# A change to a kernel

A Trainium2 kernel in Tile for eight cores. Each change is traced through the code before it is run; then its result is given, and at the end why.

## The inputs

From the reference program:

~~~python
kernel_name = 'mk_conv_preact_d4_conv_nchw16_r2_52a106'
~~~

The reference program's inputs, by name, type and shape, before any split over the cores:

~~~text
x: bfloat16 [8, 16, 64, 64]
L0_conv_W: bfloat16 [4, 4, 48, 48, 3, 3]
L0_conv_b: bfloat16 [4, 4, 48]
L1_conv_weight: bfloat16 [16, 16, 3, 3]
L2_conv_base_weight: bfloat16 [16, 16, 9, 9]
L2_conv_spline_weight: bfloat16 [16, 16, 9, 9, 8]
L2_conv_spline_scaler: bfloat16 [16, 16, 9, 9]
L2_conv_bias_weight: bfloat16 [16]
L3_conv_combinator: bfloat16 [16, 144]
L3_conv_bias: bfloat16 [16]
~~~

## The kernel

This version passes the check below.

~~~python
import ml_dtypes
import numpy as np
import concourse.bass as bass
import concourse.tile as tile
from concourse import mybir
from concourse.libnrt import PhysicalAddress
from concourse.replica_groups import get_dma_mask_from_physical, logical_to_physical_core_id
from concourse.kernels.custom_comms.mesh import tile_mesh_allgather_device
AF = mybir.ActivationFunctionType
ALU = mybir.AluOpType
F32 = mybir.dt.float32
BF = mybir.dt.bfloat16
F16 = mybir.dt.float16
PSUM = bass.MemoryType.PSUM
RIGHT, UP, DOWN = 0, 1, 2
GROUPS = {
    (0, 0): (DOWN, RIGHT), (0, 1): (DOWN, UP, RIGHT), (0, 2): (DOWN, UP, RIGHT), (0, 3): (UP, RIGHT),
    (1, 0): (DOWN, RIGHT), (1, 1): (DOWN, UP, RIGHT), (1, 2): (DOWN, UP, RIGHT), (1, 3): (UP, RIGHT),
    (2, 0): (DOWN, RIGHT), (2, 1): (DOWN, UP, RIGHT), (2, 2): (DOWN, UP, RIGHT), (2, 3): (UP, RIGHT),
    (3, 0): (DOWN,), (3, 1): (DOWN,), (3, 2): (DOWN,), (3, 3): (RIGHT,),
}
BASE = 12
RAWW = 168
NP = 27
SW = 68
def krows(c, r):
    return 64 if c == 0 else 128
def packed(c, r):
    return c == 0 or r == 3
def parity_q(c, r):
    return (c + r + 1) % 2 == 1
def nmask(deltas, force0=()):
    m = np.zeros((128, 4), np.float32)
    for q, d in enumerate(deltas):
        for n in (-1, 0, 1, 2):
            for ys in range(2):
                ok = d is not None and 0 <= n + d + ys <= 2 and (q, n) not in force0
                m[q * 32 + ys * 16:q * 32 + ys * 16 + 16, 2 - n] = float(ok)
    return m
def input_shard_spec():
    return {"x": (("core_a", "core_b", "hbm"), None, None, None)}
def kernel(tc, ins, outs):
    nc = tc.nc
    out = outs[0]
    bfn = ml_dtypes.bfloat16
    def const(arr, name, dt=np.float32):
        return nc.inline_tensor(np.ascontiguousarray(arr.astype(dt)), name=name)
    pi = np.arange(128)
    fconst = np.zeros((128, 280), np.float32)
    fconst[:, 0:128] = (pi[:, None] // 16 == pi[None, :] % 16 // 2) / 8192.0
    fconst[:, 128:256] = (pi[:, None] % 16 // 2 == pi[None, :] % 16 // 2) / 8192.0
    for p in range(128):
        for G in range(2):
            s = 4 * G + p // 32
            fconst[p, 256 + G] = 5.5 - (s + 2)
            v = abs(5.5 - (s + 2))
            fconst[p, 276 + G] = -max(2 - v, 0.0) ** 3
            fconst[p, 278 + G] = -max(1 - v, 0.0) ** 3
    fconst[:, 259] = fconst[:, 277] - 4 * fconst[:, 279]
    fconst[:, 260:264] = nmask([0, 2, 0, 2])
    fconst[:, 264:268] = nmask([0, 0, 2, 2])
    fconst[:, 268:272] = nmask([0, -1, 0, 1], {(3, 0), (3, -1), (3, 2)})
    fconst[:, 272:276] = nmask([0, 0, 0, 0])
    bc = np.zeros((128, 576), np.float32)
    bc[:, 0:128] = np.eye(128)
    for q in range(4):
        for p in range(32):
            bc[q * 32 + p, 128 + np.arange(4) * 32 + p] = 1.0
    for p in range(128):
        bc[p, 448 + p // 16 % 2 * 64 + p % 16 * 4 + p // 32] = 1.0
    bc[0, 256:272] = 1.0
    bc[1, 272:288] = 1.0
    bc[0, 288:352] = -1e30
    bc[1, 352:416] = -1e30
    with (
        tc.tile_pool(name="s", bufs=1) as sp,
        tc.tile_pool(name="w", bufs=2) as wp,
        tc.tile_pool(name="stg", bufs=4) as stg,
        tc.manual_schedule(),
    ):
        cb = sp.tile([128, 576], BF, name="cb")
        cf = sp.tile([128, 280], F32, name="cf")
        xs = sp.tile([128, 512], BF, name="xs")
        xE = sp.tile([128, 8, 64], BF, name="xE")
        xQ = sp.tile([64, 32, 64], BF, name="xQ")
        bsrc = sp.tile([50, 16], BF, name="bsrc")
        raw = sp.tile([128, NP, RAWW], BF, name="raw")
        raw1 = sp.tile([128, RAWW], BF, name="raw1")
        raw3 = sp.tile([128, 48 * 6], BF, name="raw3")
        swt = sp.tile([128, 2, 9, 9, 8], BF, name="swt")
        sct = sp.tile([128, 2, 9, 9], BF, name="sct")
        bwt = sp.tile([128, 2, 9, 9], BF, name="bwt")
        raw2 = sp.tile([128, 3, RAWW], BF, name="raw2")
        warm = sp.tile([128, 1], F32, name="warm")
        expo = sp.tile([128, 1], F32, name="expo")
        x_in = ins["x"]
        xr = x_in[0].rearrange("c (t y) w -> y c t w", y=2)
        Wrow = ins["L0_conv_W"].rearrange("c r (h o) i a b -> (c r h o) (i a b)", h=1)
        def rep8(ap):
            return bass.AP(ap.tensor, ap.offset, [[0, 8]] + [list(a) for a in ap.ap])
        def wload(q, j, delta, p0, p1, eng=nc.sync):
            d0 = BASE - 3 * delta
            eng.dma_start(out=raw[32 * q:32 * q + 32, p0:p1, d0:d0 + 144],
                              in_=Wrow[32 * p0:32 * p1, j * 144:j * 144 + 144].rearrange("(p k) f -> k p f", k=32))
        nc.vector.memset(expo[:], -0.5)
        wz = sp.tile([128, 512], BF, name="wz")
        nc.vector.memset(wz[:], 0.0)
        nc.vector.memset(raw[0:64, 0:6, 0:16], 0.0)
        nc.vector.memset(raw[0:64, 0:6, 150:RAWW], 0.0)
        nc.vector.memset(xQ[:, 0:32:31], 0.0)
        cfd = const(fconst, "cff")
        def cload(eng, p0, p1):
            eng.dma_start(out=cf[:, p0:p1], in_=cfd[:, p0:p1])
        def cbload(eng, p0, p1):
            eng.dma_start(out=cb[:, p0:p1], in_=cbd[:, p0:p1])
        cbd = const(bc, "cbf", bfn)
        nc.sync.dma_start(out=xs[:], in_=x_in[0].rearrange("c (a y) w -> (c a) (y w)", a=8))
        cload(nc.sync, 0, 128)
        nc.scalar.activation(warm[:], expo[:], AF.Silu)
        wload(0, 0, 0, 0, 6)
        wload(1, 0, 2, 0, 6)
        nc.scalar.dma_start(out=xQ[16:32, 0:32], in_=xr[0])
        nc.scalar.dma_start(out=xQ[32:48, 0:32], in_=xr[1])
        cload(nc.sync, 256, 280)
        nc.sync.dma_start(out=xQ[0:16, 1:32], in_=xr[1, :, 0:31])
        nc.sync.dma_start(out=xQ[48:64, 0:31], in_=xr[0, :, 1:32])
        cbload(nc.gpsimd, 0, 128)
        nc.gpsimd.dma_start(out=bsrc[0:48], in_=ins["L0_conv_b"].rearrange("c r (g o) -> (c r g) o", g=3))
        cbload(nc.sync, 128, 576)
        nc.gpsimd.memset(raw[:, 6:NP, 0:16], 0.0)
        nc.gpsimd.memset(raw[:, 6:NP, 150:RAWW], 0.0)
        nc.gpsimd.memset(raw3[:], 0.0)
        nc.gpsimd.memset(raw1[:], 0.0)
        nc.gpsimd.memset(raw2[:], 0.0)
        for c in range(1, 4):
            p0, p1 = 6 * c, 6 * c + 6
            wload(0, 0, 0, p0, p1)
            wload(1, 1, -1, p0, p1)
            wload(2, 2, 0, p0, p1)
            wload(3, 1, 1, p0, p1)
            if c == 1:
                nc.sync.dma_start(out=swt[:].rearrange("p a b c d -> p (a b c d)"),
                                  in_=ins["L2_conv_spline_weight"].rearrange("o (i j) k n s -> (o i) (j k n s)", j=2))
                nc.sync.dma_start(out=sct[:].rearrange("p a b c -> p (a b c)"),
                                  in_=ins["L2_conv_spline_scaler"].rearrange("o (i j) k n -> (o i) (j k n)", j=2))
            if c == 2:
                for q, j, delta in ((0, 0, 0), (1, 1, 0), (2, 0, 2), (3, 1, 2)):
                    d0 = BASE - 3 * delta
                    nc.sync.dma_start(
                        out=raw[32 * q:32 * q + 32, 24:27, d0:d0 + 144],
                        in_=ins["L0_conv_W"][1:4, 3, 0:32].rearrange("c o i a b -> o c (i a b)")[:, :, j * 144:j * 144 + 144])
        nc.sync.dma_start(out=bwt[:].rearrange("p a b c -> p (a b c)"),
                          in_=ins["L2_conv_base_weight"].rearrange("o (i j) k n -> (o i) (j k n)", j=2))
        nc.sync.dma_start(out=bsrc[48:49], in_=ins["L2_conv_bias_weight"].rearrange("(a o) -> a o", a=1))
        nc.sync.dma_start(out=bsrc[49:50], in_=ins["L3_conv_bias"].rearrange("(a o) -> a o", a=1))
        nc.sync.dma_start(out=raw1[:, BASE:BASE + 144], in_=rep8(ins["L1_conv_weight"].rearrange("o i a b -> o (i a b)")))
        nc.sync.dma_start(out=raw3[:, 96:240], in_=rep8(ins["L3_conv_combinator"][:, :]))
        cload(nc.sync, 128, 256)
        xv = x_in[0].rearrange("c (h t y) w -> h y c t w", h=4, y=2)
        for h in range(4):
            for y in range(2):
                nc.sync.dma_start(out=xE[h * 32 + y * 16:h * 32 + y * 16 + 16], in_=xv[h, y])
        ident = cb[:, 0:128]
        repl = cb[:, 128:256]
        edgeE = cb[:, 256:288]
        edgeTop = cb[:, 288:352]
        edgeBot = cb[:, 352:416]
        gmat = cf[:, 128:256]
        perm = cb[:, 448:576]
        slab = {}
        def make_slab(c, r):
            s = sp.tile([128, 34, SW], BF, name=f"slab{c}{r}", tag=f"slab{0 if c == 3 and r < 2 else c}{r}")
            slab[c, r] = s
            k = krows(c, r)
            nc.vector.memset(s[0:k, :, 1:67:65], 0.0)
            nc.vector.memset(s[0:k, 0:2, 2:66], 0.0)
            nc.vector.memset(s[0:k, 32:34, 2:66], 0.0)
            if r == 0 and c > 0:
                nc.gpsimd.memset(s[64:96].rearrange("p a b -> p (a b)").bitcast(mybir.dt.uint32), 0)
        T = sp.tile([128, 3, 2, 2 * NP, 32], BF, name="T")
        def zbuild(k, p0, p1, moff, ns=(-1, 0, 1, 2), act=True):
            z = wp.tile([128, 4, 3, 6, 32], BF, name="z", bufs=2)
            def turn(n):
                a = raw[0:k, p0, BASE + 3 * n:BASE + 3 * n + 1]
                nc.vector.transpose(z[0:k, 2 - n, :, 0:p1 - p0].rearrange("p k a b -> p a k b"),
                                    bass.AP(a.tensor, a.offset, [a.ap[0], [RAWW, p1 - p0], [1, 3], [3, 2], [9, 16]]))
            def move(n):
                rd, yo = (0, 0 - n) if n < 1 else (1, 2 - n)
                dst = T[0:k, :, rd, 2 * p0:2 * p1, 16 * yo:16 * yo + 16]
                src = z[0:k, 2 - n, :, 0:p1 - p0].rearrange("p k a (b c) -> p k (a b) c", b=2)
                mask = cf[0:k, moff + 2 - n:moff + 3 - n]
                if act and n % 2:
                    nc.gpsimd.tensor_scalar(dst, src, mask, None, op0=ALU.mult)
                elif act is True:
                    nc.scalar.activation(dst, src, AF.Copy, scale=mask)
                else:
                    nc.vector.tensor_scalar(dst, src, mask, None, op0=ALU.mult)
            return [(lambda n=n: turn(n), lambda n=n: move(n)) for n in ns]
        def wblock(c, r, g, rd, kx):
            k = krows(c, r)
            it = 2 * (23 + c) + g if (c > 0 and r == 3) else c * 12 + r * 3 + g
            return T[0:k, kx, rd, it]
        def none():
            pass
        def build_e(name, src, base, st_u, st_kx, st_ci, on_pool=False):
            z = sp.tile([128, 4, 3, 32], BF, name="ze" + name)
            t = sp.tile([128, 3, 3, 32], BF, name="te" + name)
            def zero():
                nc.gpsimd.memset(t[:].rearrange("p a b c -> p (a b c)").bitcast(mybir.dt.uint32), 0)
            def turn(bi, yo, n):
                a = src[:, base + n * st_u:base + n * st_u + 1]
                nc.vector.transpose(z[:, 2 - n], bass.AP(a.tensor, a.offset, [a.ap[0], [st_kx, 3], [st_u, 2], [st_ci, 16]]))
            def move(bi, yo, n):
                dst, src_z, mask = t[:, bi, :, 16 * yo:16 * yo + 16], z[:, 2 - n, :, 0:16], cf[:, 274 - n:275 - n]
                if on_pool:
                    nc.gpsimd.tensor_scalar(dst, src_z, mask, None, op0=ALU.mult)
                else:
                    nc.scalar.activation(dst, src_z, AF.Copy, scale=mask)
            blocks = ((0, 0, -1), (1, 0, 1), (1, 1, 0), (2, 1, 2))
            return t, zero, [(lambda i=i: [turn(*b) for b in blocks[i:i + 2]], lambda i=i: [move(*b) for b in blocks[i:i + 2]]) for i in (0, 2)]
        def warm_pe(bank, n):
            for i in range(n):
                nc.tensor.matmul(bank[:, 0:512], wz[:, 0:128], wz[:], start=True, stop=True, skip_group_check=True)
        def residual_stats(name, add, x, parts=None):
            sts = []
            for i in range(2):
                st = sp.tile([128, 2], F32, name=f"st{name}{i}")
                p = slice(256 * i, 256 * i + 256)
                add(i, p, st[:, 0:1])
                if i == 0:
                    nc.scalar.activation(junk2[:, p], x[:, p], AF.Square, accum_out=st[:, 1:2])
                else:
                    nc.vector.scalar_tensor_tensor(junk[:, p], x[:, p], 1.0, x[:, p], op0=ALU.mult, op1=ALU.mult, accum_out=st[:, 1:2])
                sts.append(st)
                if parts is not None:
                    hi, lo = parts
                    nc.vector.tensor_copy(hi[:, p], x[:, p])
                    nc.vector.tensor_tensor(lo[:, p], x[:, p], hi[:, p], op=ALU.subtract)
            return sts
        def gn_start(gp, mat):
            nc.tensor.matmul(gp, mat, epsc[:], start=True, stop=False, skip_group_check=True)
            return gp
        def gn_stats(gp, mat, sts, bank=None, fills=(0, 0)):
            for i, st in enumerate(sts):
                if bank is not None:
                    warm_pe(bank, fills[i])
                nc.tensor.matmul(gp, mat, st[:], start=False, stop=i == len(sts) - 1, skip_group_check=True)
        def gn_rstd(gp, name, mid=()):
            nv = sp.tile([128, 1], F32, name="nv" + name)
            mean = sp.tile([128, 1], F32, name="mean" + name)
            nc.vector.tensor_scalar(nv[:], gp[:, 0:1], gp[:, 0:1], gp[:, 1:2], op0=ALU.mult, op1=ALU.subtract)
            rstd = sp.tile([128, 1], F32, name="rstd" + name)
            nc.vector.tensor_scalar(nv[:], nv[:], -1.0, 1e-5, op0=ALU.mult, op1=ALU.max)
            nc.gpsimd.tensor_tensor(rstd[:], nv[:], expo[:], op=ALU.pow)
            nc.vector.tensor_copy(mean[:], gp[:, 0:1])
            for f in mid:
                f()
            return rstd, mean
        junk = sp.tile([128, 512], BF, name="junk")
        junk2 = sp.tile([128, 512], BF, name="junk2")
        epsc = sp.tile([128, 2], F32, name="epsc")
        nc.vector.memset(epsc[:, 0:1], 0.0)
        nc.vector.memset(epsc[:, 1:2], 1e-5 * 512)
        with (
            tc.tile_pool(name="ps", bufs=5, space=PSUM) as pp,
            tc.tile_pool(name="psx", bufs=2, space=PSUM) as px,
            tc.tile_pool(name="ps1", bufs=1, space=PSUM) as pq,
        ):
            st0 = sp.tile([128, 2], F32, name="st0")
            for cr in ((0, 0), (0, 1), (0, 2), (1, 0)):
                make_slab(*cr)
            nc.vector.tensor_scalar(junk[:], xs[:], 1.0, 0.0, op0=ALU.mult, op1=ALU.add, accum_out=st0[:, 0:1])
            nc.scalar.activation(junk2[:], xs[:], AF.Square, accum_out=st0[:, 1:2])
            small = pq.tile([128, 512], F32, name="small")
            wbank = pp.tile([128, 512], F32, name="bank")
            warm_pe(wbank, 6)
            gp = gn_start(small[:, 0:2], cf[:, 0:128])
            gn_stats(gp, cf[:, 0:128], [st0])
            warm_pe(wbank, 4)
            zA = zbuild(64, 0, 2, 260, (-1, 0), False)
            rstd0, mean0 = gn_rstd(gp, "0")
            for k in range(2):
                for zf in zA:
                    zf[k]()
            brep = sp.tile([48, 8, 16], BF, name="brep")
            nc.vector.tensor_copy(brep[:], bsrc[0:48].unsqueeze(1).to_broadcast([48, 8, 16]))
            bps = small[:, 16:64]
            nc.tensor.matmul(bps, brep[:].rearrange("p a b -> p (a b)"), ident[0:48, 0:48], start=True, stop=True)
            warm_pe(wbank, 3)
            nb0 = sp.tile([128, 1], F32, name="nb0")
            nc.vector.scalar_tensor_tensor(nb0[:], mean0[:, 0:1], -1.0, rstd0[:], op0=ALU.mult, op1=ALU.mult)
            s00 = slab[0, 0]
            def norm(eng, p, a, b):
                dst, src, sc, bi = s00[p, 1 + a:1 + b, 2:66], xQ[p, a:b], rstd0[p], nb0[p]
                if eng is nc.scalar:
                    eng.activation(dst, src, AF.Identity, scale=sc, bias=bi)
                else:
                    eng.tensor_scalar(dst, src, sc, bi, op0=ALU.mult, op1=ALU.add)
            norm(nc.scalar, slice(0, 64), 1, 11)
            norm(nc.gpsimd, slice(0, 48), 31, 32)
            norm(nc.vector, slice(0, 64), 0, 1)
            nc.vector.memset(s00[0:16, 1:2, 2:66], 0.0)
            norm(nc.vector, slice(0, 64), 11, 31)
            bias = sp.tile([128, 48], F32, name="bias")
            nc.vector.tensor_copy(bias[:], bps)
            zB = zbuild(64, 2, 6, 260, (-1, 0), "mixed")
            for k in range(2):
                for zf in zB:
                    zf[k]()
            bcell = sp.tile([128, 48], F32, name="bcell")
            def read_idx(c, r, rd):
                return (1 if parity_q(c, r) else 0) + rd
            V, P, A, D = nc.vector, nc.gpsimd, nc.scalar, nc.sync
            def targets(c, r, g):
                if g == UP:
                    d = (c + 1, r - 1)
                    base = 2 if parity_q(*d) else 1
                    return [(d, 1, base, (V, V, V, V)), (d, 3, base - 1, (P, P, V, V))]
                d = (c + 1, r) if g == RIGHT else (c, r + 1)
                if d[0] == 0:
                    return [(d, 0, 1, (V, V, V, V)), (d, 1, 0, (A, A, V, V) if r == 0 else (A, V, V, V))]
                e = (P, V, P, V) if (c, r, g) == (0, 0, RIGHT) else (V, V, A, P) if c == 3 else (D, D, D, D) if g == RIGHT and (c, r) not in ((1, 3), (2, 2), (2, 3)) else (V, V, V, V)
                if d[1] == 3:
                    q = 0 if g == RIGHT else 1
                    return [(d, q, 1, (V, V, V, V) if c == 3 else e), (d, q + 2, 0, (A, P, A, P) if c == 3 else (P, P, V, V) if e[0] is V else e)]
                return [(d, 0 if g == RIGHT else 2, 1, e)]
            def place(c, r, g, src, p0, n, ch, half=None):
                for d, q, base, engs in targets(c, r, g):
                    eng = engs[ch]
                    if half is not None:
                        eng = (((V, V, V, V), (V, V, V, A)) if q < 3 and d[1] < 3 else ((V, V, V, V), (V, V, V, V)) if q < 3 else ((V, P, V, P), (V, A, P, A)))[half][ch]
                    lo = max(base + p0, 0)
                    hi = min(base + p0 + n, 34)
                    sk = lo - base - p0
                    dst, val = slab[d][32 * q:32 * q + 32, lo:hi, 2:66], src[:, sk:sk + hi - lo]
                    if eng is D and n == 8:
                        continue
                    if eng is D:
                        eng.dma_start(out=dst, in_=val)
                    elif eng is A:
                        eng.copy(dst, val)
                    else:
                        eng.tensor_copy(dst, val)
            fin = [None]
            rstage = [sp.tile([128, 8, SW], BF, name=f"rstage{i}") for i in range(4)]
            def slabs_a():
                for q in range(3):
                    p = slice(32 * q, 32 * q + 32)
                    nc.vector.tensor_copy(bcell[p, 0:16], bias[p, 0:48].rearrange("p (c g) -> p g c", g=3)[:, (DOWN, UP, RIGHT)[q]])
                for cr in ((0, 3), (1, 1)):
                    make_slab(*cr)
                for t in rstage:
                    nc.vector.memset(t[:, :, 0:2], 0.0)
                    nc.vector.memset(t[:, :, 66:68], 0.0)
            def slabs_b():
                for cr in ((1, 2), (1, 3)):
                    make_slab(*cr)
            def rounds(c, r, g, split=False):
                k, X = krows(c, r), slab[c, r]
                outq = not parity_q(c, r)
                last = (c, r) == (3, 3)
                halves = ((0, 4), (4, 8)) if split else ((0, 8),)
                banks = [small, px.tile([128, 256], F32, name="xbank")] if last else [pp.tile([128, 512], F32, name="bank") for _ in halves]
                bank = banks[0]
                steps = [(rd, kx) for rd in range(1 if packed(c, r) else 2) for kx in range(3)]
                it = c * 12 + r * 3 + g
                rowwise = any(e[0] is D for *_, e in targets(c, r, g))
                if not last:
                    if rowwise:
                        full = rstage[0]
                        rstage.append(rstage.pop(0))
                        s = full[:, :, 2:66]
                    else:
                        s = stg.tile([128, 8, 64], BF, name="stage", bufs=6)[:]
                if outq:
                    nc.tensor.matmul(bank[0:32, 0:64], edgeE[0:k], edgeTop[0:k], start=True, stop=False, skip_group_check=True)
                for (a, b), bk in zip(halves, banks):
                    for st, (rd, kx) in enumerate(steps):
                        for q in range(4):
                            i = read_idx(c, r, rd) + 8 * q
                            nc.tensor.matmul(bk[32 * q:32 * q + 32, 0:64 * (b - a)], wblock(c, r, g, rd, kx), X[0:k, i + a:i + b, 1 + kx:65 + kx],
                                             start=(st == 0 and not (outq and q == 0 and a == 0)), stop=(st == len(steps) - 1), skip_group_check=True)
                if last:
                    fin[:] = banks
                    return
                for (a, b), bk in zip(halves, banks):
                    nc.scalar.activation(s[:, a:b], bk[:, 0:64 * (b - a)].rearrange("p (a b) -> p a b", b=64), AF.Relu, bias=bias[:, it:it + 1])
                    if rowwise:
                        for d, q, base, engs in targets(c, r, g):
                            if engs[0] is D:
                                for k in range(4):
                                    D.dma_start(out=slab[d][32 * q:32 * q + 32, base + 8 * k:base + 8 * k + 8].rearrange("p i w -> p (i w)"),
                                                in_=full[32 * k:32 * k + 32].rearrange("p i w -> p (i w)"))
                    for q in range(4):
                        place(c, r, g, s[32 * q:32 * q + 32, a:b], 8 * q + a, b - a, q, a // 4 if split else None)
            def extras(c, r):
                k, X = krows(c, r), slab[c, r]
                gs = [g for g in (DOWN, UP, RIGHT) if g in GROUPS[c, r]]
                bank = px.tile([128, 256], F32, name="xbank")[:, 0:64]
                steps = [(rd, kx) for rd in range(1 if packed(c, r) else 2) for kx in range(3)]
                for g in gs:
                    q = (DOWN, UP, RIGHT).index(g)
                    nc.tensor.matmul(bank[32 * q:32 * q + 32], edgeE[0:k], edgeBot[0:k], start=True, stop=False, skip_group_check=True)
                for st, (rd, kx) in enumerate(steps):
                    for g in gs:
                        q = (DOWN, UP, RIGHT).index(g)
                        i = read_idx(c, r, rd) + 32
                        nc.tensor.matmul(bank[32 * q:32 * q + 32], wblock(c, r, g, rd, kx), X[0:k, i:i + 1, 1 + kx:65 + kx],
                                         start=False, stop=(st == len(steps) - 1), skip_group_check=True)
                s = stg.tile([128, 1, 64], BF, name="xstage", bufs=6)
                qs = [(DOWN, UP, RIGHT).index(g) for g in gs]
                if len(gs) == 3:
                    nc.scalar.activation(s[0:96, 0], bank[0:96], AF.Relu, bias=bcell[0:96, c * 4 + r:c * 4 + r + 1])
                else:
                    for q in qs:
                        nc.scalar.activation(s[32 * q:32 * q + 32, 0], bank[32 * q:32 * q + 32], AF.Relu, bias=bcell[32 * q:32 * q + 32, c * 4 + r:c * 4 + r + 1])
                for g, q in zip(gs, qs):
                    place(c, r, g, s[32 * q:32 * q + 32], 32, 1, 3)
            xb = sp.tile([128, 512], F32, name="xb")
            negb = sp.tile([128, 1], F32, name="negb")
            b23 = sp.tile([128, 2], F32, name="b23")
            b2, b3 = b23[:, 0:1], b23[:, 1:2]
            brow = sp.tile([50, 2, 8, 16], BF, name="brow")
            def late_rows():
                nc.vector.tensor_copy(brow[:, 0], bsrc[:].unsqueeze(1).to_broadcast([50, 8, 16]))
                nc.vector.tensor_copy(brow[:, 1].rearrange("p a b -> p (a b)").rearrange("p (y o h) -> p y o h", y=2, h=4), bsrc[:].unsqueeze(1).unsqueeze(3).to_broadcast([50, 2, 16, 4]))
            def late_sum():
                for i, b in ((0, b2), (1, b3)):
                    nc.tensor.matmul(small[:, 64 + i:65 + i], brow[:, i].rearrange("p a b -> p (a b)"), ident[0:50, 48 + i:49 + i], start=True, stop=True, skip_group_check=True)
                nc.vector.tensor_copy(b23[:], small[:, 64:66])
            def x_plus_bias():
                nc.vector.tensor_scalar(xb[:], xE[:].rearrange("p a b -> p (a b)"), bias[:, 45:46], None, op0=ALU.add)
                nc.vector.tensor_scalar(negb[:], bias[:, 45:46], -1.0, None, op0=ALU.mult)
            swp = sp.tile([128, 2, 9, 9, 8], F32, name="swp")
            red = sp.tile([128, 9, 2, 9], F32, name="red")
            redb = sp.tile([128, 9, 2, 9], BF, name="redb")
            dsw = nc.dram_tensor("dsw", [9, 2, 128, 18], BF)
            def spl_mul(j):
                nc.gpsimd.tensor_tensor(swp[:, j].rearrange("p k n s -> p (k n) s"), swt[:, j].rearrange("p k n s -> p (k n) s"),
                                        sct[:, j].rearrange("p k n -> p (k n)").unsqueeze(2).to_broadcast([128, 81, 8]), op=ALU.mult)
            def spl_red(j, a, b):
                nc.vector.tensor_reduce(red[:, a:b, j], swp[:, j, :, :, a:b].rearrange("p k n s -> p s n k"), axis=mybir.AxisListType.X, op=ALU.add)
            def spl_base():
                for j in range(2):
                    nc.vector.tensor_reduce(red[:, 8, j], bwt[:, j].rearrange("p k n -> p n k"), axis=mybir.AxisListType.X, op=ALU.add)
            def spl_scale():
                nc.vector.tensor_scalar(redb[:, 0:8], red[:, 0:8], -1.0 / 6.0, None, op0=ALU.mult)
                nc.vector.tensor_copy(redb[:, 8], red[:, 8])
                for i in range(2):
                    nc.sync.dma_start(out=dsw[:, i].rearrange("s p e -> p s e"), in_=redb[:].rearrange("p s a b -> p s (a b)"))
            def spl_load():
                da = dsw[:]
                nc.sync.dma_start(out=raw2[:, 0:2, BASE:BASE + 144], in_=bass.AP(da.tensor, da.offset, [[144, 128], [4 * 4608, 2], [1, 144]]))
                nc.sync.dma_start(out=raw2[:, 2, BASE:BASE + 144], in_=bass.AP(da.tensor, da.offset + 8 * 4608, [[0, 4], [144, 32], [1, 144]]))
            te1, zero1, w1 = build_e("1", raw1, BASE + 8, -3, -1, 9)
            te3, zero3, w3 = build_e("3", raw3, 96, 48, 16, 1)
            t2 = [build_e(f"2{i}", raw2[:, i], BASE, 3, 1, 9, i == 2) for i in range(3)]
            bd3 = sp.tile([128, 3, 3, 128], BF, name="bd3")
            of3 = sp.tile([128, 2, 3, 128], BF, name="of3")
            of1 = sp.tile([128, 2, 3, 128], BF, name="of1")
            of2 = sp.tile([128, 2, 3, 128], BF, name="of2")
            def of_fill(of, te, wrap):
                nc.gpsimd.memset(of[:].rearrange("p a b c -> p (a b c)").bitcast(mybir.dt.uint32), 0)
                for q in range(4):
                    p = slice(32 * q, 32 * q + 32)
                    for o, bi, dq in ((0, 0, 1), (1, 2, -1)):
                        if 0 <= q + dq < 4 or wrap:
                            c0 = 32 * ((q + dq) % 4)
                            nc.gpsimd.tensor_copy(of[p, o, :, c0:c0 + 32], te[p, bi])
            def bd3_zero():
                nc.gpsimd.memset(bd3[:].rearrange("p a b c -> p (a b c)").bitcast(mybir.dt.uint32), 0)
                nc.gpsimd.memset(of3[:].rearrange("p a b c -> p (a b c)").bitcast(mybir.dt.uint32), 0)
            def bd3_fill(q):
                p = slice(32 * q, 32 * q + 32)
                def cols(ap, h):
                    return ap.rearrange("p k (y c h) -> p k y c h", y=2, h=4)[:, :, :, :, h]
                def halves(ap):
                    return ap.rearrange("p k (y c) -> p k y c", y=2)
                for bi in range(3):
                    nc.gpsimd.tensor_copy(cols(bd3[p, bi], q), halves(te3[p, bi]))
                if q < 3:
                    nc.gpsimd.tensor_copy(cols(of3[p, 0], q + 1), halves(te3[p, 0]))
                if q > 0:
                    nc.gpsimd.tensor_copy(cols(of3[p, 1], q - 1), halves(te3[p, 2]))
            FS = {}
            def fs_pads():
                for key, cr, col in (((0, 0), (0, 2), 276), ((0, 1), (0, 3), 278), ((1, 0), (1, 0), 259)):
                    f = FS[key] = sp.tile([128, 34, 66], F16, name=f"fs{key[0]}{key[1]}", tag=f"slab{cr[0]}{cr[1]}")
                    v0 = cf[:, col:col + 1]
                    nc.vector.tensor_copy(f[:, 0:34:33, :], v0.unsqueeze(2).to_broadcast([128, 2, 66]))
                    nc.vector.tensor_copy(f[:, 1:33, 0:66:65], v0.unsqueeze(2).to_broadcast([128, 32, 2]))
            def slabs2():
                for r in range(4):
                    make_slab(2, r)
            def slabs3():
                for r in range(4):
                    make_slab(3, r)
            def rest(*fs):
                return [(lambda: [f() for f in fs], none)]
            zeros = [zero1, zero3, t2[0][1], t2[1][1], t2[2][1]]
            prepv = (rest(slabs_a) + zbuild(128, 6, 9, 268) + rest(slabs_b) + rest(slabs2) + zbuild(128, 9, 11, 268) + zbuild(128, 12, 15, 268)
                     + zbuild(128, 24, 27, 264, (-1, 0))
                     + rest(slabs3) + zbuild(128, 15, 17, 268) + zbuild(128, 19, 23, 268)
                     + rest(lambda: spl_red(0, 0, 4), lambda: spl_red(0, 4, 8)) + rest(lambda: spl_red(1, 0, 4), lambda: spl_red(1, 4, 8))
                     + rest(spl_base, spl_scale) + w1 + w3
                     + rest(fs_pads) + rest(x_plus_bias, late_rows))
            plan = [((0, 0), "D", 0), ((0, 0), "R", 1), ((0, 1), "D", 2), ((0, 1), "x", 0), ((0, 1), "U", 2), ((0, 1), "R", 1),
                    ((0, 2), "D", 2), ((0, 2), "U", 1), ((1, 0), "D", 1), ((1, 0), "x", 1), ((0, 2), "R", 2), ((1, 0), "R", 2),
                    ((0, 3), "U", 2), ((0, 3), "x", 0), ((1, 1), "D", 1), ((1, 1), "U", 1), ((0, 3), "R", 1), ((1, 1), "R", 2),
                    ((1, 2), "D", 1), ((1, 2), "x", 0), ((2, 0), "D", 1), ((1, 2), "U", 1), ((2, 0), "R", 1), ((1, 2), "R", 2),
                    ((1, 3), "U", 2), ((2, 1), "D", 2), ((2, 1), "x", 0), ((2, 1), "U", 2), ((1, 3), "R", 2), ((2, 1), "R", 2),
                    ((2, 2), "D", 2), ((3, 0), "D", 2), ((3, 0), "x", 0), ((2, 2), "U", 1), ((2, 3), "x", 0), ((2, 3), "U", 0), ((2, 2), "R", 0),
                    ((3, 1), "D", 0), ((2, 3), "R", 0), ((3, 2), "x", 0), ((3, 2), "D", 0), ((3, 3), "R", 0)]
            pool = {16: [lambda: spl_mul(0)], 17: [lambda: spl_mul(1)], 19: zeros[:2], 20: zeros[2:], 24: [bd3_zero], 30: [spl_load],
                    29: [lambda: of_fill(of1, te1, True)]}
            for i, (cr, what, n) in enumerate(plan):
                for f, _ in prepv[:n]:
                    f()
                if cr == (3, 1):
                    late_sum()
                if i in (2, 6):
                    warm_pe(pp.tile([128, 512], F32, name="bank"), 5 if i == 2 else 3)
                if cr in ((3, 2), (3, 3)):
                    warm_pe(pp.tile([128, 512], F32, name="bank"), 2 if what == "x" else 0 if what == "D" else 5)
                if what == "x":
                    if not parity_q(*cr):
                        extras(*cr)
                else:
                    rounds(*cr, {"D": DOWN, "U": UP, "R": RIGHT}[what], split=(cr, what) in (((3, 1), "D"), ((3, 2), "D"), ((3, 3), "R")))
                for _, f in prepv[:n]:
                    f()
                for f in pool.get(i, ()):
                    f()
                prepv = prepv[n:]
            assert not prepv, len(prepv)
            tu = sp.tile([128, 3, 3, 32], BF, name="tu")
            x1 = sp.tile([128, 512], F32, name="x1")
            st1 = residual_stats("1", lambda i, p, st: nc.vector.scalar_tensor_tensor(x1[:, p], fin[i][:, 0:256], negb[:], xb[:, p], op0=ALU.max, op1=ALU.add, accum_out=st), x1)
        def padded(name):
            s = sp.tile([128, 8, 66], BF, name=name)
            nc.gpsimd.memset(s[:, :, 0:66:65], 0.0)
            return s
        h1, h2, h3 = padded("h1"), padded("h2"), padded("h3")
        def econv_quarter(dst, H, bd, of, i):
            lo, hi = 2 * i, 2 * i + 2
            def mm(lhs, a, b, bi, kx):
                nc.tensor.matmul(dst[:, 64 * (a - lo):64 * (b - lo)], lhs, H[:, (a + bi - 1) % 8:(b + bi - 2) % 8 + 1, kx:kx + 64], start=False, stop=False, skip_group_check=True)
            for kx in range(3):
                mm(bd[:, 1, kx], lo, hi, 1, kx)
            for kx in range(3):
                mm(bd[:, 0, kx], max(lo, 1), hi, 0, kx)
                mm(bd[:, 2, kx], lo, min(hi, 7), 2, kx)
                if i == 0:
                    mm(of[:, 0, kx], 0, 1, 0, kx)
                if i == 3:
                    mm(of[:, 1, kx], 7, 8, 2, kx)
        def pairs_of(dst, a, b):
            if isinstance(dst, list):
                dst, a, b = dst[a // 4], a % 4, a % 4 + b - a
            return dst[:, 64 * a:64 * b]
        def econv_t(dst, H, te, of, first, last):
            def part(a, b):
                return pairs_of(dst, a, b)
            def tap(q, bi, kx, a, b, start=False):
                mm(part(a, b)[32 * q:32 * q + 32], te[32 * q:32 * q + 32, bi, kx],
                   H[32 * q:32 * q + 32, a + bi - 1:b + bi - 1, kx:kx + 64], start=start, stop=False, skip_group_check=True)
            mm = nc.tensor.matmul
            for a, b in ((0, 4), (4, 8)) if isinstance(dst, list) else ((0, 8),):
                for kx in (1, 0, 2):
                    for q in range(4):
                        tap(q, 1, kx, a, b, first and kx == 1)
                for kx in range(3):
                    for q in range(4):
                        tap(q, 0, kx, max(a, 1), b)
                    for q in range(4):
                        tap(q, 2, kx, a, min(b, 7))
                for kx in range(3):
                    if a == 0:
                        mm(part(0, 1), of[:, 0, kx], H[:, 7:8, kx:kx + 64], start=False, stop=False, skip_group_check=True)
                    if b == 8:
                        mm(part(7, 8), of[:, 1, kx], H[:, 0:1, kx:kx + 64], start=False, stop=last and kx == 2, skip_group_check=True)
        def v3(ap):
            return ap.rearrange("p (a b) -> p a b", b=64)
        with (
            tc.tile_pool(name="pe", bufs=1, space=PSUM) as pe,
            tc.tile_pool(name="pq2", bufs=1, space=PSUM) as pq,
        ):
            small = pq.tile([128, 16], F32, name="small")
            wbank = pe.tile([128, 512], F32, name="wbank")
            def accs(name):
                return [pe.tile([128, 256], F32, name=f"acc{name}{i}", tag=f"acc{i}") for i in range(2)]
            def gn(i, sts, fill, fills=(0, 0), mid=()):
                gp = gn_start(small[:, 2 * i:2 * i + 2], gmat)
                gn_stats(gp, gmat, sts, wbank, fills)
                warm_pe(wbank, fill)
                return gn_rstd(gp, str(i), mid)
            def neg_mean(mean, rstd, name):
                nb = sp.tile([128, 1], F32, name="nb" + name)
                nc.vector.scalar_tensor_tensor(nb[:], mean[:, 0:1], -1.0, rstd[:], op0=ALU.mult, op1=ALU.mult)
                return nb
            def normed(H, x, rstd, mean, nb):
                nc.scalar.activation(H[:, 0:3, 1:65], v3(x[:, 0:192]), AF.Identity, scale=rstd[:], bias=nb[:])
                nc.vector.tensor_scalar(H[:, 3:8, 1:65], v3(x[:, 192:512]), mean[:, 0:1], rstd[:], op0=ALU.subtract, op1=ALU.mult)
            rstd1, mean1 = gn(1, st1, 6, mid=[f for f, _ in t2[2][2]])
            nb1 = neg_mean(mean1, rstd1, "1")
            normed(h1, x1, rstd1, mean1, nb1)
            nc.vector.tensor_copy(h1[:, :, 0:1], h1[:, :, 64:65])
            nc.vector.tensor_copy(h1[:, :, 65:66], h1[:, :, 1:2])
            for i in (0, 1):
                for f, _ in t2[i][2]:
                    f()
            for i in (2, 0, 1):
                for _, f in t2[i][2]:
                    f()
                if i == 2:
                    of_fill(of2, t2[2][0], False)
            acc1 = accs("1")
            econv_t(acc1, h1, te1, of1, True, True)
            x2 = sp.tile([128, 512], F32, name="x2")
            x2h = sp.tile([128, 512], BF, name="x2h")
            x2l = sp.tile([128, 512], BF, name="x2l")
            st2 = residual_stats("2", lambda i, p, st: nc.vector.scalar_tensor_tensor(x2[:, p], acc1[i][:], 1.0, x1[:, p], op0=ALU.mult, op1=ALU.add, accum_out=st), x2, (x2h, x2l))
            XR = pe.tile([128, 4, 512], F32, name="XR")
            rstd2, mean2 = gn(2, st2, 0, (1, 1))
            nc.gpsimd.tensor_scalar(tu[:].rearrange("p a b c -> p (a b c)"), t2[0][0][:].rearrange("p a b c -> p (a b c)"), -4.0, None, op0=ALU.mult)
            m25 = sp.tile([128, 1], F32, name="m25")
            nc.vector.tensor_scalar(m25[:], mean2[:, 0:1], -2.5, None, op0=ALU.mult)
            for src, s in ((x2h, True), (x2l, False)):
                warm_pe(wbank, 0 if s else 1)
                for h in range(4):
                    p = slice(32 * h, 32 * h + 32)
                    nc.tensor.matmul(XR[:, h], repl[p], src[p], start=s, stop=not s)
            warm_pe(wbank, 14)
            scl = sp.tile([128, 1], F32, name="scl")
            nc.vector.tensor_scalar(scl[:], rstd2[:], 2.5, None, op0=ALU.mult)
            bG = sp.tile([128, 2], F32, name="bG")
            for G in range(2):
                nc.vector.scalar_tensor_tensor(bG[:, G:G + 1], m25[:], rstd2[:], cf[:, 256 + G:257 + G], op0=ALU.mult, op1=ALU.add)
            nb2 = neg_mean(mean2, rstd2, "2")
            vt, ut, wt = {}, {}, {}
            def feat_v(G, j):
                v = vt[G, j] = sp.tile([128, 1024], F16, name=f"v{G}{j}", tag=f"slab2{2 * G + j}")
                v4, xj = v[:].rearrange("p (h c) -> p h c", h=4), XR[:, :, 256 * j:256 * j + 256]
                if (G, j) == (0, 1):
                    signed = wp.tile([128, 1024], F16, name="signed")
                    nc.vector.tensor_scalar(signed[:].rearrange("p (h c) -> p h c", h=4), xj, scl[:], bG[:, G:G + 1], op0=ALU.mult, op1=ALU.add)
                    return lambda: nc.vector.tensor_scalar(v[:].bitcast(mybir.dt.uint16), signed[:].bitcast(mybir.dt.uint16), 0x7FFF, None, op0=ALU.bitwise_and)
                nc.scalar.activation(v4, xj, AF.Abs, scale=scl[:], bias=bG[:, G:G + 1])
            def feat_uw(G, j):
                v = vt[G, j]
                u = ut[G, j] = wp.tile([128, 1024], F16, name="u") if G == 0 else sp.tile([128, 1024], F16, name=f"u1{j}", tag=f"slab1{2 + j}")
                w = wt[G, j] = wp.tile([128, 1024], F16, name="w")
                nc.vector.tensor_scalar(w[:], v[:], 2.0, 2.0, op0=ALU.min, op1=ALU.subtract)
                nc.vector.tensor_scalar(u[:], v[:], 1.0, 1.0, op0=ALU.min, op1=ALU.subtract)
                wt[G, j, 2] = wp.tile([128, 1024], F16, name="w2")
                ut[G, j, 2] = wp.tile([128, 1024], F16, name="u2") if G == 0 else sp.tile([128, 1024], F16, name=f"u21{j}", tag=f"slab3{2 + j}")
            def square(k, G, j, eng):
                t = (wt, ut)[k]
                if eng is nc.scalar:
                    eng.activation(t[G, j, 2][:], t[G, j][:], AF.Square, scale=2.0 if (G, k) == (1, 1) else 1.0)
                else:
                    assert (G, k) != (1, 1)
                    eng.tensor_tensor(t[G, j, 2][:], t[G, j][:], t[G, j][:], op=ALU.mult)
            def quads(ap):
                return ap.rearrange("p (h e w) -> p h e w", h=4, e=4)
            def rows_of(f, j):
                return f[:, 1:33, 1:65].rearrange("p (h e) w -> p h e w", e=8)[:, :, 4 * j:4 * j + 4]
            def feat_3(k, G, j):
                t = (wt, ut)[k]
                dst = rows_of(FS[G, k], j) if G == 0 else quads(t[G, j][:])
                nc.vector.tensor_tensor(dst, quads(t[G, j, 2][:]), quads(t[G, j][:]), op=ALU.mult)
            def feat_diff(j):
                nc.vector.tensor_tensor(rows_of(FS[1, 0], j), quads(wt[1, j][:]), quads(ut[1, j][:]), op=ALU.subtract)
            base2 = pe.tile([128, 512], F32, name="base2", tag="wbank")
            acc2 = accs("2")
            def spline(dst, k, G, parts, first=False):
                te = tu if k else t2[G][0]
                for bi, a, b in parts:
                    for kx in range(3):
                        for h in range(4):
                            i = 8 * h + bi
                            p = slice(32 * h, 32 * h + 32)
                            nc.tensor.matmul(pairs_of(dst, a, b)[p], te[:, bi, kx], FS[G, k][:, i + a:i + b, kx:kx + 64],
                                             start=first and bi == 1 and kx == 0, stop=False, skip_group_check=True)
            A, P, V = nc.scalar, nc.gpsimd, nc.vector
            feat_v(0, 0)
            absolute = feat_v(0, 1)
            feat_uw(0, 0)
            absolute()
            nc.scalar.activation(h2[:, :, 1:65], v3(x2[:]), AF.Silu, scale=rstd2[:], bias=nb2[:])
            square(1, 0, 0, P)
            feat_uw(0, 1)
            square(0, 0, 0, A)
            square(0, 0, 1, A)
            square(1, 0, 1, P)
            feat_v(1, 0)
            feat_v(1, 1)
            feat_3(0, 0, 0)
            feat_3(0, 0, 1)
            feat_uw(1, 0)
            square(1, 1, 0, A)
            square(0, 1, 0, A)
            feat_3(1, 0, 0)
            feat_uw(1, 1)
            square(0, 1, 1, P)
            square(1, 1, 1, A)
            feat_3(1, 0, 1)
            feat_3(1, 1, 0)
            feat_3(0, 1, 0)
            feat_3(1, 1, 1)
            feat_diff(0)
            feat_3(0, 1, 1)
            feat_diff(1)
            for q in range(4):
                bd3_fill(q)
            econv_t(base2, h2, t2[2][0], of2, True, False)
            every_tap = [(bi, 0, 8) for bi in (1, 0, 2)]
            spline(base2, 0, 0, every_tap)
            spline(base2, 1, 0, every_tap)
            x2b = sp.tile([128, 512], F32, name="x2b")
            nc.vector.scalar_tensor_tensor(x2b[:], base2[:], b2, x2[:], op0=ALU.add, op1=ALU.add)
            spline(acc2, 0, 1, ((1, 0, 4), (0, 1, 4), (2, 0, 3)), True)
            spline(acc2, 0, 1, ((0, 0, 1), (2, 3, 4)))
            spline(acc2, 0, 1, ((1, 4, 8), (0, 4, 8), (2, 4, 8)), True)
            x3 = sp.tile([128, 512], F32, name="x3")
            x3h = sp.tile([128, 512], BF, name="x3h")
            x3l = sp.tile([128, 512], BF, name="x3l")
            st3 = residual_stats("3", lambda i, p, st: nc.vector.scalar_tensor_tensor(x3[:, p], acc2[i][:], 1.0, x2b[:, p], op0=ALU.mult, op1=ALU.add, accum_out=st), x3)
            nc.scalar.copy(x3h[:], x3[:])
            XR3 = pe.tile([128, 4, 512], F32, name="XR3", tag="XR")
            acc3 = [a[:, 0:128] for a in accs("3")]
            acc3.append(pe.tile([128, 512], F32, name="acc32", tag="wbank")[:, 0:128])
            acc3.append(XR3[:, 2, 0:128])
            wbank = XR3[:, 0]
            warm_pe(wbank, 2)
            gp3 = gn_start(small[:, 6:8], gmat)
            gn_stats(gp3, gmat, st3)
            warm_pe(wbank, 2)
            rstd3, mean3 = gn_rstd(gp3, "3", [lambda: nc.vector.tensor_tensor(x3l[:], x3[:], x3h[:], op=ALU.subtract)])
            for x3p in (x3h, x3l):
                for i in range(4):
                    nc.tensor.matmul(acc3[i], perm, x3p[:, 128 * i:128 * i + 128], start=x3p is x3h, stop=False, skip_group_check=True)
            warm_pe(wbank, 1)
            nb3 = neg_mean(mean3, rstd3, "3")
            normed(h3, x3, rstd3, mean3, nb3)
            ys = [sp.tile([64, 2, 2, 64], BF, name=f"y{i}") for i in range(4)]
            for i in range(4):
                econv_quarter(acc3[i], h3, bd3, of3, i)
                for yo in range(2):
                    p = slice(64 * yo, 64 * yo + 64)
                    dst, src = ys[i][:, :, yo], v3(acc3[i][p])
                    if i % 2 == 0:
                        nc.scalar.activation(dst, src, AF.Identity, bias=b23[p, 1:2])
                    else:
                        nc.vector.tensor_scalar(dst, src, b23[p, 1:2], None, op0=ALU.add)
        ov = out.rearrange("n c (h y) w -> (c h) n (y w)", h=4)
        every = [sp.tile([64, 8, 256], BF, name=f"every{i}") for i in range(4)]
        with tc.collective(replica_groups=[list(range(8))], shared_outs=[e[:] for e in every], sems=4) as cc:
            for arm in tc.SwitchCoreId([mybir.EngineType.Pool, mybir.EngineType.SP]):
                rank = arm.logical % 8
                root = logical_to_physical_core_id(arm.logical - rank, arm.node_id_4)
                mask = get_dma_mask_from_physical(int(arm) % 128, root)
                pa = PhysicalAddress.from_phys(root, node_id=arm.node_id_4)
                if rank == 0:
                    for i in range(2):
                        nc.sync.dma_start(out=ov[:, 0, 256 * i:256 * i + 256], in_=ys[i][:].rearrange("p a b c -> p (a b c)"))
                for i in range(4):
                    cc.remote_dma(every[i][:, rank], ys[i][:].rearrange("p a b c -> p (a b c)"),
                                  remote_sem=cc.sems[i], pid=pa.pnc, routing_id=pa.rid, dma_engine_mask=mask)
                if rank == 0:
                    per = sum(bin(get_dma_mask_from_physical(logical_to_physical_core_id(arm.logical + r, arm.node_id_4), root)).count("1") for r in range(8))
                    for i in range(4):
                        cc.wait_inc(cc.sems[i], per, acquire=[every[i][:]])
                    for i in range(4):
                        k = int(i < 2)
                        nc.sync.dma_start(out=ov[:, k:8, 256 * i:256 * i + 256], in_=every[i][:, k:8])
~~~

## The check

Each version is built for the chip and then run in the instruction-level simulator with its race detector on. The run must end, and the outputs must be finite and agree with the reference within bounds. A version can fail by a data race, a semaphore race, a deadlock, NaN or inf, wrong values, a read of memory that it has not written, or a refusal by the build. The simulator fills memory that was never written with NaN and refuses most reads of bytes that still belong to an earlier tile. Tile gives a tile its slot at its first write; tiles of one tag take their slots in the order in which the code first writes them, while other ready work may be reordered; a deadlock over slots is found when the kernel is built.

## Change 1, to the kernel above

~~~diff
--- before.py
+++ after.py
@@ -621,15 +621,17 @@
             x2l = sp.tile([128, 512], BF, name="x2l")
             st2 = residual_stats("2", lambda i, p, st: nc.vector.scalar_tensor_tensor(x2[:, p], acc1[i][:], 1.0, x1[:, p], op0=ALU.mult, op1=ALU.add, accum_out=st), x2, (x2h, x2l))
             XR = pe.tile([128, 4, 512], F32, name="XR")
+            XRj = XR[:].rearrange("p b c -> p (b c)").rearrange("p (j h c) -> p j h c", j=2, h=4)
             rstd2, mean2 = gn(2, st2, 0, (1, 1))
             nc.gpsimd.tensor_scalar(tu[:].rearrange("p a b c -> p (a b c)"), t2[0][0][:].rearrange("p a b c -> p (a b c)"), -4.0, None, op0=ALU.mult)
             m25 = sp.tile([128, 1], F32, name="m25")
             nc.vector.tensor_scalar(m25[:], mean2[:, 0:1], -2.5, None, op0=ALU.mult)
             for src, s in ((x2h, True), (x2l, False)):
                 warm_pe(wbank, 0 if s else 1)
-                for h in range(4):
+                for i in range(8):
+                    h, j = i % 4, (i + i // 4) % 2
                     p = slice(32 * h, 32 * h + 32)
-                    nc.tensor.matmul(XR[:, h], repl[p], src[p], start=s, stop=not s)
+                    nc.tensor.matmul(XRj[:, j, h], repl[p], src[p, 256 * j:256 * j + 256], start=s, stop=not s, skip_group_check=True)
             warm_pe(wbank, 14)
             scl = sp.tile([128, 1], F32, name="scl")
             nc.vector.tensor_scalar(scl[:], rstd2[:], 2.5, None, op0=ALU.mult)
@@ -640,7 +642,7 @@
             vt, ut, wt = {}, {}, {}
             def feat_v(G, j):
                 v = vt[G, j] = sp.tile([128, 1024], F16, name=f"v{G}{j}", tag=f"slab2{2 * G + j}")
-                v4, xj = v[:].rearrange("p (h c) -> p h c", h=4), XR[:, :, 256 * j:256 * j + 256]
+                v4, xj = v[:].rearrange("p (h c) -> p h c", h=4), XRj[:, j]
                 if (G, j) == (0, 1):
                     signed = wp.tile([128, 1024], F16, name="signed")
                     nc.vector.tensor_scalar(signed[:].rearrange("p (h c) -> p h c", h=4), xj, scl[:], bG[:, G:G + 1], op0=ALU.mult, op1=ALU.add)
~~~

### Trace

1. Hunks in order.
 - Hunk 1a adds `XRj`, a view of the four-bank PSUM tile `XR` as [128, j=2, h=4, 256] fp32.
 - Hunk 1b replaces four 512-column matmuls per source (`XR[:, h]`) by eight 256-column matmuls into `XRj[:, j, h]`, with `start=s`, `stop=not s`, and adds `skip_group_check=True`.
 - Hunk 2 makes `feat_v` read `XRj[:, j]` instead of `XR[:, :, 256*j:256*j+256]`. No tag, semaphore or pool changes.

2. View and banks. `XR` holds 4 × 512 = 2048 fp32 per partition, and 2 × 4 × 256 = 2048. Element offset of (j, h) is 1024j + 256h, so its bank is 2j + h//2 and its half is left for even h, right for odd h. Bank 0 holds (0,0) and (0,1); bank 1 holds (0,2) and (0,3); bank 2 holds (1,0) and (1,1); bank 3 holds (1,2) and (1,3). No output crosses a bank: 256 fp32 are 1 KiB.

3. Operands. `repl[p]` is [32, 128] bf16 and `src[p, 256*j:256*j+256]` is [32, 256] bf16, both starting at partition 32h. The output is 128 partitions × 256 columns fp32. All are legal for TensorE. The source columns 256j..256j+255 match the old half j, so the addressing is right.

4. Loop by hand, i → (h, j) → bank/half:
 - i=0: (0,0) → bank 0 left
 - i=1: (1,1) → bank 2 right
 - i=2: (2,0) → bank 1 left
 - i=3: (3,1) → bank 3 right
 - i=4: (0,1) → bank 2 left
 - i=5: (1,0) → bank 0 right
 - i=6: (2,1) → bank 3 left
 - i=7: (3,0) → bank 1 right
 All eight pairs appear once, and each bank is written by two different matmuls of one pass.

5. Do two row tiles meet in one bank × quadrant? Bank 0 takes row group 0 at i=0 and row group 1 at i=5, over all four quadrants. The Trainium skill's PSUM page says different row tiles may not access one bank at the same time. Four other matmuls stand between them, and i=4 reuses row group 0 after i=0; the TensorE page says matmuls start and end in program order. The nearest same-bank distance in a pass is three (i=1 to i=4, and i=3 to i=6). i=4 uses row group 0 and i=1 row group 1, with i=2 and i=3 between on groups 2 and 3. Those four could run nearly together, but i=4 needs row group 0, which i=0 occupies until it has streamed its 256 columns, and i=1 begins only a few nanoseconds after i=0. The tail of i=1 against the head of i=4 is therefore close, and not proved apart by any printed line. This stays a possibility only.

6. Do the accumulation flags survive the shared banks? In the `x2h` pass `s` is True, so all eight matmuls carry `start=True`. The same PSUM page states that such a matmul clears the written-bits of the whole 2 KiB bank over the quadrants written, not just its own columns. In bank 0, i=0 writes the left half and sets its bits; i=5 then clears the bank's bits and sets only the right half's. Data of the left half stays, but its bits are clear.

7. In the `x2l` pass `start=False`. At i=0 the left half of bank 0 has clear bits, so the product overwrites: the `x2h` contribution is replaced by `x2l`. At i=5 the right half has set bits and adds properly. The same happens in bank 2 right (i=1, cleared by i=4), bank 1 left (i=2, cleared by i=7) and bank 3 right (i=3, cleared by i=6). Four of the eight (j, h) blocks end as `x2l` alone. The `warm_pe(wbank, 1)` between passes touches another bank and restores nothing. `skip_group_check=True` drops the group check that could object.

8. Size of the damage. `x2l` is `x2` minus its bf16 rounding, a small residue. For (j,h) = (0,0), (1,1), (0,2), (1,3), `feat_v` computes |scl·residue + bG|, near a constant, instead of the normalized input. The values are finite, and they feed `feat_uw`, `FS`, `spline` and `x3`. Half of the spline inputs are wrong. The output effect scales with the spline weights, whose magnitudes are not printed.

9. The readers. `feat_v(0, 0)` on ScalarE now reads banks 0–1 and `feat_v(0, 1)` on VectorE banks 2–3, so these two become bank-disjoint. Each view has shape [128, 4, 256], matching `v4` and `signed`. The later `XR3` reuse of tag `XR` is untouched.

10. Weighing: the lost `x2h` partial sums occur on every schedule; the row-tile proximity of step 5 is only possible. No NaN source appears, since every byte of `XR` is written. The forecast is finite but wrong outputs.

Verdict before the run: it gives wrong values (chance of passing: 5 in 100).

### Result

The version failed with a data race.

~~~text
concourse.bass_interp.WorkerRaceCondition: Worker process crashed during simulation: 1 (exit code 1), 2 (exit code 1), 3 (exit code 1), 4 (exit code 1), 5 (exit code 1), 6 (exit code 1), 7 (exit code 1), 8 (exit code 1)
Worker 1 raised bass_rust.PsumBankConflict: PSUM bank conflict (core 0): PE WRITE(XR_1824) and the earlier PE WRITE(XR_1824) both use PSUM bank 5, partitions 0-31, and nothing orders them: the earlier instruction is PE instruction #1868 and engine PE is only synchronized with PE instructions through #1857. PSUM collision: two Tensor Engine matmuls from different row tiles (stationary operands at SBUF partitions 32 and 0, tiling mode 32x128) write the same PSUM bank quadrant (partitions 0-127 and 0-127) without ordering. The PE array runs different row tiles of one tiling mode concurrently; on  [cut]
Prior Instruction I-1841 :  PE Matmult wait:S[DVE_88]>=319 out=[dt.float32@XR_1824_set+1280:[[2048, 128], [1, 256]]] in=[dt.bfloat16@x2h_1812_set+16640:[[512, 32], [1, 256]], dt.bfloat16@cb_105_set+18560:[[576, 32], [1, 128]]] start_tensor_calc=True stop_tensor_calc=False tile_size=(32, 128) tile_position=(32, 0) ldweights=False  layer=timed_kernel
Current Instruction I-1844 :  PE Matmult out=[dt.float32@XR_1824_set+1024:[[2048, 128], [1, 256]]] in=[dt.bfloat16@x2h_1812_set+256:[[512, 32], [1, 256]], dt.bfloat16@cb_105_set+128:[[576, 32], [1, 128]]] start_tensor_calc=True stop_tensor_calc=False tile_size=(32, 128) tile_position=(0, 0) ldweights=False  layer=timed_kernel
Prior Instruction Traceback:
File "kernel.py", line 634, in kernel
nc.tensor.matmul(XRj[:, j, h], repl[p], src[p, 256 * j:256 * j + 256], start=s, stop=not s, skip_group_check=True)
E
~~~

## Trying a fix

Step 5 found it as a possibility: I-1841 is i=1 (row 32, `+1280`), I-1844 is i=4 (row 0, `+1024`), sharing PSUM bank 5. Any two-bank `j` layout mixes row groups, so the stationary must span all rows. Steps 6-7's cleared bits are a second fault, mended too.

~~~diff
--- before.py
+++ after.py
@@ -615,4 +615,9 @@
                 if i == 2:
                     of_fill(of2, t2[2][0], False)
+            replh = xs[:].rearrange("p (h c) -> p h c", h=4)
+            nc.vector.memset(xs[:], 0.0)
+            for h in range(4):
+                p = slice(32 * h, 32 * h + 32)
+                nc.vector.tensor_copy(replh[p, h], repl[p])
             acc1 = accs("1")
             econv_t(acc1, h1, te1, of1, True, True)
@@ -631,6 +636,5 @@
                 for i in range(8):
                     h, j = i % 4, (i + i // 4) % 2
-                    p = slice(32 * h, 32 * h + 32)
-                    nc.tensor.matmul(XRj[:, j, h], repl[p], src[p, 256 * j:256 * j + 256], start=s, stop=not s, skip_group_check=True)
+                    nc.tensor.matmul(XRj[:, j, h], replh[:, h], src[:, 256 * j:256 * j + 256], start=s and i < 4, stop=not s, skip_group_check=True)
             warm_pe(wbank, 14)
             scl = sp.tile([128, 1], F32, name="scl")
~~~

All eight outputs now come from one full-height tile, zero outside quadrant h, so no two row tiles meet in a bank. Matmuls i=0 to 3 open banks 0, 2, 1 and 3 once each; i=4 to 7 find clear bits and overwrite their own halves. `xs` is dead after the first statistics, so no space is added. The remaining risk is a check of the widened operands or mixed groups in one bank, which weighs little. Chance of passing: 89 in 100.

The patched version was refused by the build.

~~~text
(StreamTranspose: I-233)Source Kernel "test_kernel:timed_kernel"File "kernel.py",line 185 [INTERNAL_ERROR] [NCC_IXCG824] StreamTranspose src pattern num_elem must be 1 - Please open a support ticket at https:/issues/new. You may also be able to obtain more information using the 'XLA_IR_DEBUG' and 'XLA_HLO_DEBUG' environment variables.
~~~

### A second try, on top of the first

The build stopped on I-233 before any race result, so the run neither confirms nor refutes the first try; the PSUM conflict is not reported. I-233 is a StreamTranspose at line 185, the `nc.vector.transpose` in `turn` of `zbuild`, which neither change 1 nor the first try edits. Its source has four free dims: `[RAWW, p1 - p0]`, `[1, 3]`, `[3, 2]`, `[9, 16]`. Steps 1 and 3 cannot be merged, since kx must run slower than the pair. The message asks for a `num_elem` of 1, likely in the outermost free dim; `build_e` transposes with three only. Why the refusal shows now is not given by the message. A repair has to supply a source without that dim: one transpose per part, writing `z[0:k, 2 - n, :, i]`, moves the same blocks.

~~~diff
--- before.py
+++ after.py
@@ -182,7 +182,8 @@
             z = wp.tile([128, 4, 3, 6, 32], BF, name="z", bufs=2)
             def turn(n):
-                a = raw[0:k, p0, BASE + 3 * n:BASE + 3 * n + 1]
-                nc.vector.transpose(z[0:k, 2 - n, :, 0:p1 - p0].rearrange("p k a b -> p a k b"),
-                                    bass.AP(a.tensor, a.offset, [a.ap[0], [RAWW, p1 - p0], [1, 3], [3, 2], [9, 16]]))
+                for i in range(p1 - p0):
+                    a = raw[0:k, p0 + i, BASE + 3 * n:BASE + 3 * n + 1]
+                    nc.vector.transpose(z[0:k, 2 - n, :, i],
+                                        bass.AP(a.tensor, a.offset, [a.ap[0], [1, 3], [3, 2], [9, 16]]))
             def move(n):
                 rd, yo = (0, 0 - n) if n < 1 else (1, 2 - n)
~~~

Each transpose now has the source form of `build_e`: three blocks of 2 by 16 elements, written to three runs of 32. The parts cover the same bytes of `z`, so `move` reads the same values. The VectorE stream gains instructions but no tile. The risk is that the refusal has a cause outside this pattern, or that the first try's full-height matmuls, not yet seen to run, fail; the former weighs more. Chance of passing: 70 in 100.

The patched version passed the check.

The run confirms both patches together; neither was passed alone, and the patched version was not run on a chip. Full-height `replh` cures the race and keeps the two-bank `j` views, but gives up row-tile overlap. "must span all rows" is too strong: a real ordering would also do. The `zbuild` cause was a guess: the kernel passed with that four-dim source.

## Why change 1 failed

The deciding rule is on the Trainium skill's PSUM page: different row tiles of one tiling mode must not write one bank × quadrant at the same time, and software must order them. Issue order was all that stood between the two writes, and starting and finishing in program order does not stop row tiles from overlapping. Before the change, `XR[:, h]` gave each h a whole bank, so every bank saw one row tile within the group.

A chip is exposed too: the page records error 1004 at 4 or more columns, and these matmuls have 256. Whether this pair overlaps on a chip was not run.

The later build refusal is a separate matter. It names the source pattern of a StreamTranspose, and splitting that transpose by part was enough to clear it. Since the kernel passed with the unsplit form, the four free dims alone do not explain the refusal, and no run shows what does.

The trace in hindsight. Step 5 found the exact pair and the right page, then closed with "This stays a possibility only". It asked whether timing might keep the two apart, when the rule asks for ordering that software supplies. Its own facts pointed the other way: i=4 can enter row group 0 when i=0 leaves it, while i=1, issued a few nanoseconds after i=0, is still finishing.

Step 10 then ranked the certain wrong values first. The race stopped the simulation in the first pass, before any output was compared, so the wrong values could not be met first.

Steps 6 and 7 stand by the PSUM page, though no run tested that second fault alone. The patched version lacks it: `start=s and i < 4` clears each bank once per `x2h` pass, and the later matmuls find clear bits and overwrite only their own halves.

To carry over. When a matmul group is re-laid so that outputs from different row tiles share a PSUM bank and quadrant, check for real ordering between those writes, since distance in the queue is not ordering. Check too that a second `start=True` in that bank and quadrant does not clear bits a later accumulation needs.
